# A change to a kernel

A Trainium2 kernel in raw Bass. Each change is traced through the code before it is run; then its result is given, and at the end why.

## The kernel

This version passes the check below. Parts that the changes do not touch are left out, as marked.

~~~python
from contextlib import ExitStack
import concourse.bass as bass
from concourse import mybir
F32 = mybir.dt.float32
BF16 = mybir.dt.bfloat16
I32 = mybir.dt.int32
ALU = mybir.AluOpType
ACT = mybir.ActivationFunctionType
AX = mybir.AxisListType
P = 128
EPS = 1e-5
NEG_BIG = -1.0e38
# ... lines 13 to 15 left out
STEPS = 8
TILES = STEPS * SUB
# ... lines 18 to 26 left out
class Shapes:
    def __init__(self, x, src, gat_W, w1, w2):
        self.N, self.D = x.shape
        self.E = src.shape[0]
        self.H = gat_W.shape[1]
# ... lines 32 to 46 left out
        self.BATCH = -(-(self.BLOCKS + self.NT) // STEPS)
        self.SG = -(-(self.BATCH * STEPS + STEPS) // P)
# ... lines 49 to 55 left out
class Core:
    def __init__(self, nc, ctx):
        self.nc, self.ctx = nc, ctx
        self.used = []
    def sem(self, name):
        self.used.append(self.nc.alloc_semaphore(name))
        return self.used[-1]
# ... lines 63 to 66 left out
    def sems(self, name, n):
        return [self.sem(f"{name}_{j}") for j in range(n)]
    def sb(self, ctx, name, shape, dt=F32):
        return ctx.enter_context(self.nc.sbuf_tensor(name, shape, dt))
    def ps(self, ctx, name, shape, dt=F32):
# ... lines 72 to 75 left out
    def __init__(self, eng, sem, start=0):
        self.eng, self.sem, self.n = eng, sem, start
# ... lines 78 to 85 left out
class RoundTable:
# ... lines 87 to 89 left out
    def fetch(self, i):
# ... lines 91 to 93 left out
        _, values = self.nc.values_load_multi_w_load_instructions(
            self.row[:, bass.ds(start + skip, n)], engines=(self.engine,), min_val=0, max_val=self.top,
# ... lines 96 to 98 left out
def staged(eng, steps, stages, depth, tables=()):
    def tick(i, j):
        for s, stage in stages:
            back, slot = (0, j - s) if j >= s else (1, j - s + depth)
            if not isinstance(i, int):
                stage(i - back, slot, i * depth + (j - s), False)
            elif 0 <= i * depth + j - s < steps:
                stage(i - back, slot, i * depth + j - s, i == back)
# ... lines 107 to 109 left out
    rounds = steps // depth
# ... lines 111 to 114 left out
    with eng.Fori(2, rounds) as i:
# ... lines 116 to 118 left out
    if any(lag for lag, _ in stages):
        fetch(rounds)
    for j in range(max(lag for lag, _ in stages)):
        tick(rounds, j)
# ... lines 123 to 126 left out
def setup(k, S, ins, C):
# ... lines 128 to 131 left out
    tr = k.sem("wfb_transposed")
    with ExitStack() as ctx:
# ... lines 134 to 141 left out
        def row(v):
            return v.rearrange("(a d) -> a d", a=1).partition_broadcast(P) if len(v.shape) == 1 else v
        loads = [
            *[(C.waug[:, t, 0:S.W - 1].rearrange("p (h c) -> p h c", c=S.HW)[:, :, 0:S.HD],
               ins["L0_gnn_W"][t * P:(t + 1) * P, :, :]) for t in range(2)],
            (att[:, 0, :], ins["L0_gnn_att_src"].rearrange("h d -> (h d)").partition_broadcast(P)),
            (att[:, 1, :], ins["L0_gnn_att_dst"].rearrange("h d -> (h d)").partition_broadcast(P)),
            (C.gat_bias[:, :], ins["L0_gnn_bias"].partition_broadcast(P)),
            (C.gamma[:, :], ins["L0_ffn_gamma"].partition_broadcast(P)),
            (C.beta[:, :], ins["L0_ffn_beta"].partition_broadcast(P)),
            (C.wr[:, :, :], ins["L0_ffn_Wr"].rearrange("(c p) n -> p c n", p=P)),
            (C.br[:, :], ins["L0_ffn_br"].partition_broadcast(P)),
            (wraw[:, 0, :], ins["L1_gnn_W_f"]),
            (wraw[:, 1, :], ins["L1_gnn_W_b"]),
            (C.gnn_bias[:, :], ins["L1_gnn_bias_param"].partition_broadcast(P)),
            (C.wg[:, :, :], ins["L1_ffn_gate_w"].rearrange("(c p) n -> p c n", p=P)),
            (C.bg[:, :], ins["L1_ffn_gate_b"].partition_broadcast(P)),
# ... lines 159 to 169 left out
        def _(dve):
# ... lines 171 to 176 left out
            c.mark(dve.tensor_copy(C.wiota[:, :], wi[:, :]))
            c.mark(dve.memset(C.ones[:, :], 1.0))
            c.mark(dve.memset(C.eps[:, :], EPS))
            c.mark(dve.memset(C.one[:, :], 1.0))
# ... lines 181 to 189 left out
            dve.wait_ge(tr, 1)
            c.link(dve.tensor_copy(C.wfb[:, :, :], pt[:, :, :].rearrange("p (c a) n -> p c (a n)", c=2)))
        @block.tensor
        def _(pe):
# ... lines 194 to 198 left out
            last.then_inc(tr, 1)
def project_nodes(k, S, C, tag, x_res, rhs, n_out, out_sb, xn_all=None, load_x=None, affine=None, zeroed=(), xn_rows=None):
# ... lines 201 to 214 left out
    with ExitStack() as ctx:
# ... lines 216 to 226 left out
        def tile_of(t, g, j):
            return t[:, bass.ds(g * GROUP + j, 1), :].rearrange("p a d -> p (a d)")
# ... lines 229 to 253 left out
        def _(dve):
            if load_x is not None:
                dve.wait_ge(xl, 1 + 16 * (S.NT // GROUP + 1))
            def group(g, first):
# ... lines 258 to 261 left out
                for j in range(GROUP):
                    dve.wait_ge(ln, at + (j + 1))
                    dve.nop(nofuse=True)
# ... lines 265 to 302 left out
        def _(act):
            def root(g):
# ... lines 305 to 307 left out
                else:
                    act.wait_ge(ln, g * ops + 2 * GROUP)
                    nc.scalar.activation(sd[:, :], mv[:, :, 1], ACT.Sqrt, bias=C.eps[:, 0:1]).then_inc(rt, 1)
# ... lines 311 to 380 left out
def edge_lists(k, S, ins, T):
# ... lines 382 to 391 left out
    with ExitStack() as ctx:
# ... lines 393 to 407 left out
        def cells(first, pitch, parts, groups):
            return bass.AP(tensor=dst.tensor, offset=first, ap=[[pitch, parts], [P * BLK, groups], [1, 1]])
# ... lines 410 to 443 left out
        def _(dve):
            c = Chain(dve, ch)
            def flat(t):
# ... lines 447 to 451 left out
            c.mark(dve.tensor_scalar(flat(hi_i), flat(si), P.bit_length() - 1, None, ALU.arith_shift_right))
            c.mark(dve.tensor_scalar(flat(sf), flat(si), float(S.ROWS - 1), None, ALU.min))
            c.mark(dve.tensor_copy(df[:, :, :], di[:, :, own]))
            dve.wait_ge(ch, 3)
            c.mark(dve.tensor_copy(hi[:, :], flat(hi_i)))
            c.mark(dve.scalar_tensor_tensor(out=lo[:, :], in0=flat(hi_i), scalar=-float(P), in1=flat(si),
                                            op0=ALU.mult, op1=ALU.add))
            c.mark(dve.scalar_tensor_tensor(out=flat(low), in0=flat(hi_i), scalar=-float(P), in1=flat(si),
# ... lines 460 to 462 left out
            dve.tensor_scalar(flat(fs), flat(fs), NEG_BIG, None, ALU.mult)
            c.mark(dve.tensor_scalar(flat(fe), flat(fe), NEG_BIG, None, ALU.mult))
class SourceCount:
    def __init__(self, k, S, C, T, ctx, out):
        self.S, self.C, self.T, self.out = S, C, T, out
# ... lines 468 to 484 left out
    def onehots(self, dve, t):
        if t >= 2:
            dve.wait_ge(self.cu, t - 1)
        at = slice(t * CH, (t + 1) * CH)
        for out, data, w in ((self.ohl, self.lo, P), (self.ohh, self.hi, self.S.NT)):
            shape = [P, CH // 2, w, 2]
            last = dve.tensor_tensor(out[:, t % 2, :, :, :],
                                     data[:, at].rearrange("p (u t) -> p u t", t=2).unsqueeze(2).to_broadcast(shape),
                                     self.io[:, 0:w, :].unsqueeze(1).to_broadcast(shape), ALU.is_equal)
        last.then_inc(self.co, 1)
# ... lines 495 to 503 left out
def edge_tables(k, S, C, ins, T):
    nc = k.nc
    NB, NJ, NQ, SG = S.BLOCKS, S.BATCHES, S.SUPER, S.SG
    GS = P // STEPS
# ... lines 508 to 518 left out
    sg = k.sems("step_rows_gathered", SG)
# ... lines 520 to 525 left out
    rg = k.sems("block_rows_gathered", NJ)
# ... lines 527 to 530 left out
    with ExitStack() as ctx:
        d0 = k.sb(ctx, "block_first", [1, NB], I32)
        d1 = k.sb(ctx, "block_last", [1, NB], I32)
        e0 = k.sb(ctx, "block_first_unit", [1, NB], I32)
        e1 = k.sb(ctx, "block_last_unit", [1, NB], I32)
        gf = k.sb(ctx, "group_first", [1, NB])
        gl_f = k.sb(ctx, "group_last", [1, NB])
        row = k.sb(ctx, "unit_rows", [1, 2, 2, NB])
        un = k.sb(ctx, "unit_counts", [1, NB])
        zero = k.sb(ctx, "unit_zero", [1, NB])
        wide = k.sb(ctx, "unit_rows_wide", [P, 2, 2, NB])
        cmp = k.sb(ctx, "unit_compare", [P, NB])
        junk = k.sb(ctx, "unit_junk", [P, NB])
# ... lines 544 to 548 left out
        sb = k.sb(ctx, "step_block", [P, SG])
# ... lines 550 to 578 left out
        half = -(-NB // 2)
        cuts = [(a, min(a + half, NB)) for a in (0, half)]
# ... lines 581 to 585 left out
        def _(sp):
            ends = dst[0:(NB - 1) * BLK].rearrange("(a b e) -> a b e", a=1, e=BLK)
            last = dst[(NB - 1) * BLK:S.E].rearrange("(a e) -> a e", a=1)
            sp.dma_start(d0[:, 0:NB - 1], ends[:, :, 0], allow_slow_non_contiguous=True).then_inc(ld, 16)
            sp.dma_start(d1[:, 0:NB - 1], ends[:, :, BLK - 1], allow_slow_non_contiguous=True).then_inc(ld, 16)
            sp.dma_start(d0[:, NB - 1:NB], last[:, 0:1]).then_inc(ld, 16)
            sp.dma_start(d1[:, NB - 1:NB], last[:, S.E - (NB - 1) * BLK - 1:]).then_inc(ld, 16)
# ... lines 593 to 597 left out
            for j in range(SG):
                sp.wait_ge(sd, j + 1)
                at = slice(j * P, (j + 1) * P)
                sp.dma_start(T.local[at, :], sl[:, j, :]).then_inc(sv, 16)
# ... lines 602 to 607 left out
                for m in range(GS):
                    for rows, own in ((T.idx, sx), (T.minus, sn)):
                        sp.dma_start(rows[j * GS + m, :, :],
                                     own[:, j, m * STEPS:(m + 1) * STEPS, :].rearrange("p k t -> p (k t)")).then_inc(xs, 16)
# ... lines 612 to 624 left out
        def _(pool):
# ... lines 626 to 629 left out
            for j in range(SG):
                pool.indirect_dma_start(
                    out=sr[:, j, :, :, :].rearrange("p a t e -> p (a t e)"), out_offset=None, in_=T.gat[:, :],
                    in_offset=bass.IndirectOffsetOnAxis(ap=sb_i[:, j:j + 1], axis=0)).then_inc(sg[j], 16)
            pool.wait_ge(bi, 1)
            for j in range(NJ):
                pool.indirect_dma_start(
                    out=vr[:, j, :, :].rearrange("p a e -> p (a e)"), out_offset=None, in_=T.gnn[:, :],
                    in_offset=bass.IndirectOffsetOnAxis(ap=bk_i[:, j:j + 1], axis=0)).then_inc(rg[j], 16)
        @block.vector
        def _(dve):
# ... lines 641 to 646 left out
            c.link(dve.tensor_scalar(rep[:, 1, :], C.wiota[0:UNITS, 0:1].to_broadcast([UNITS, P]), 0.0, None,
# ... lines 648 to 653 left out
            for m, shift in enumerate((P.bit_length() - 1, QUAD.bit_length() - 1)):
# ... lines 655 to 658 left out
                c.link(dve.tensor_tensor(row[:, m, 1, 0:NB - 1], gf[:, 1:NB], gl_f[:, 0:NB - 1], ALU.is_equal))
                c.mark(dve.tensor_scalar(un[:, 0:1], gl_f[:, 0:1], 1.0, None, ALU.add))
                c.link(dve.tensor_tensor(un[:, 1:NB], gl_f[:, 1:NB], gl_f[:, 0:NB - 1], ALU.subtract))
                c.link(dve.tensor_tensor(un[:, 1:NB], un[:, 1:NB], row[:, m, 1, 0:NB - 1], ALU.add))
                c.link(dve.tensor_tensor_scan(row[:, m, 0, :], zero[:, :], un[:, :], 0.0, ALU.add, ALU.add))
                dve.nop(nofuse=True).then_inc(rr, 1)
# ... lines 665 to 669 left out
            def place(m, groups, block_of, shared):
                for j in range(groups):
                    c.link(dve.tensor_scalar(cmp[:, :], wide[:, m, 0, :], kn[:, j:j + 1], 0.0, ALU.is_le, ALU.add,
                                             accum_out=block_of[:, j:j + 1]))
                    c.link(dve.tensor_tensor_reduce(out=junk[:, :], in0=cmp[:, :], in1=wide[:, m, 1, :], scale=1.0,
# ... lines 675 to 683 left out
            dve.nop(nofuse=True).then_inc(bs, 1)
# ... lines 685 to 690 left out
            dve.nop(nofuse=True).then_inc(bi, 1)
            count.table(dve)
            for j in range(SG):
# ... lines 694 to 700 left out
                for t in counted(j):
                    count.onehots(dve, t)
            for j in range(NJ):
                dve.wait_ge(rg[j], 16)
                dve.tensor_scalar(vr[:, j, 0, :], vr[:, j, 0, :], gc[:, j:j + 1], None, ALU.subtract).then_inc(cr, 1)
                for t in counted(SG + j):
                    count.onehots(dve, t)
# ... lines 708 to 765 left out
def gat_edges(k, S, C, T, acc):
    nc = k.nc
    H, HD, HW, W, NT = S.H, S.HD, S.HW, S.W, S.NT
    NB = S.BATCH
    RING = 4
    FEATS = W - 1
    TH = TILES * H
    PIECES = 3
    BANKS = 4
    PART = TILES // 4
    CHAIN = 9
    io = k.sem("gat_iota")
    cn = k.sem("gat_constants_ready")
    wt = k.sem("gat_windows_loaded")
# ... lines 780 to 789 stand in the diff
    vr = k.sem("gat_dst_terms_read")
    us = k.sem("gat_src_terms_packed")
    xt = k.sem("gat_src_terms_turned")
    ct = k.sem("gat_tile_totals_ready")
    cm = k.sem("gat_tile_totals_moved")
    cs = k.sem("gat_tile_carries_ready")
    ce = k.sem("gat_tile_carries_moved")
    mx = k.sem("gat_maxima_ready")
# ... lines 798 to 800 left out
    ms = k.sem("gat_messages_ready")
    rp = k.sem("gat_rescale_ready")
    rs = k.sem("gat_window_rescaled")
    sc = k.sem("gat_step_summed")
    ad = k.sem("gat_step_added")
    ch = k.sem("gat_exponent_chain")
    with ExitStack() as ctx:
        tab = k.sb(ctx, "gat_windows", [1, S.SG * P], I32)
# ... lines 809 to 817 stand in the diff
        tsel = k.sb(ctx, "gat_tile_select", [TH, TILES])
# ... lines 819 to 825 stand in the diff
        pp = k.sb(ctx, "gat_previous", [H, 1])
        car = k.sb(ctx, "gat_carries", [TH, 2])
        junk = k.sb(ctx, "gat_junk", [TH, 2, TILES])
        u = k.sb(ctx, "gat_src_terms", [P, TH])
        v = k.sb(ctx, "gat_dst_terms", [P, TILES, H])
        z = k.sb(ctx, "gat_sums", [P, 2 * TH + H])
        q = k.sb(ctx, "gat_exponents", [P, TH + H])
        f = k.sb(ctx, "gat_factors", [1, 2, H])
        pXM = k.ps(ctx, "gat_turned_ps", [P, 2, P])
        pX, pM = pXM[:, 0, :], pXM[:, 1, :]
        pW = k.ps(ctx, "gat_numerators_ps", [P, TILES, H])
        pV = k.ps(ctx, "gat_dst_terms_ps", [P, TILES, PIECES, H])
# ... lines 838 to 841 left out
        def until(eng, sem, value):
            if not isinstance(value, int) or value > 0:
                eng.wait_ge(sem, value)
        def rounds(eng, slot, tail):
            for n in range(RING):
                slot(n, 0, n)
            with eng.Fori(1, NB // RING) as i:
                for a in range(RING):
                    slot(i * RING + a, i, RING + a)
            for n in range(NB, NB + tail):
                slot(n, n // RING, n)
        def windows(engine, first, n):
            _, values = nc.values_load_multi_w_load_instructions(
                tab[0:1, bass.ds(first, n)], engines=(engine,), min_val=0, max_val=NT - 1,
                skip_runtime_bounds_check_because="the windows were clamped to their range when they were built")
            return values
# ... lines 858 to 863 stand in the diff
                    sp.wait_ge(ga[b], i * (16 * TILES))
                    sp.nop(nofuse=True)
                sp.dma_start(idx[:, b, :], T.idx[bass.ds(n, 1), :, :].rearrange("a p t -> p (a t)")).then_inc(li[b], 16)
                if a >= RING:
                    sp.wait_ge(oc, n - (RING - 1))
                    sp.nop(nofuse=True)
                sp.dma_start(tgt[:, b, :], T.minus[bass.ds(n, 1), :, :].rearrange("a p t -> p (a t)")).then_inc(lk[b], 16)
                if a >= RING:
                    sp.wait_ge(mx, n - (RING - 1))
                    sp.nop(nofuse=True)
                rows = T.flags[bass.ds(n * TILES, TILES), :]
# ... lines 875 to 885 stand in the diff
            pool.iota(sel_i[:, :], pattern=[[H, TILES]], base=0, channel_multiplier=-1).then_inc(io, 1)
            def slot(n, i, a):
                b = a % RING
                pool.wait_ge(li[b], i * 16 + 16)
                pool.nop(nofuse=True)
                if a >= RING:
                    pool.wait_ge(sc, n * STEPS - STEPS * (RING - 1))
                    pool.nop(nofuse=True)
                for t in range(TILES):
                    pool.indirect_dma_start(
                        out=g[:, b, t, :], out_offset=None, in_=T.h[:, :],
                        in_offset=bass.IndirectOffsetOnAxis(ap=idx[:, b, t:t + 1], axis=0)).then_inc(ga[b], 16)
# ... lines 898 to 904 stand in the diff
                nc.scalar.copy(u[:, :].rearrange("p (t h) -> p t h", h=H),
                               g[:, b, :, 0:FEATS].rearrange("p t (h c) -> p t h c", c=HW)[:, :, :, HD]).then_inc(us, 1)
            def numerators(k, a):
                b = a % RING
                act.wait_ge(eq, k + 1)
                nc.scalar.activation(pW[:, :, :].rearrange("p t h -> p (t h)"), q[:, 0:TH], ACT.Exp)
# ... lines 911 to 923 stand in the diff
                if a >= RING:
                    act.wait_ge(sc, n * STEPS - STEPS * (RING - 1))
                for t in range(TILES):
# ... lines 927 to 943 stand in the diff
            dve.wait_ge(io, 1)
            dve.tensor_copy(run[:, 0, 0:TILES], sel_i[:, :]).then_inc(cn, 1)
            dve.memset(cb[:, :, :, :], NEG_BIG).then_inc(cn, 1)
# ... lines 947 to 965 stand in the diff
                dve.wait_ge(xt, k + 1)
                dve.tensor_tensor_scan(run[:, 0, :], fl[:, b, 0, :], pX, NEG_BIG, ALU.add, ALU.max).then_inc(ch, 1)
                dve.tensor_tensor_scan(run[:, 1, ::-1], fl[:, b, 1, ::-1], pXM[:, 0, ::-1], NEG_BIG, ALU.add, ALU.max).then_inc(ch, 1)
                dve.wait_ge(ch, k * CHAIN + 2)
                dve.tensor_scalar(rhs[:, 0, :], tsel[:, :], run[:, 0, P - 1:P], None, ALU.mult)
                dve.tensor_scalar(rhs[:, 1, :], tsel[:, :], run[:, 1, 0:1], None, ALU.mult).then_inc(ct, 1)
            def carries(k, a):
# ... lines 973 to 984 left out
            def maxima(k, a):
                b = a % RING
                dve.wait_ge(ce, k + 1)
                for n in range(2):
                    dve.tensor_tensor_reduce(out=junk[:, n, :], in0=pH[:, A_CAR + n * TILES:A_CAR + (n + 1) * TILES],
                                             in1=tsel[:, :], scale=1.0, scalar=0.0, op0=ALU.mult, op1=ALU.add,
                                             accum_out=car[:, n:n + 1]).then_inc(ch, 1)
                dve.wait_ge(ch, k * CHAIN + 4)
                dve.tensor_tensor_scan(run[:, 0, :], fl[:, b, 0, :], pX, car[:, 0:1], ALU.add, ALU.max).then_inc(ch, 1)
                dve.wait_ge(ch, k * CHAIN + 5)
                dve.tensor_tensor_scan(run[:, 1, ::-1], fl[:, b, 1, ::-1], run[:, 0, ::-1], car[:, 1:2],
                                       ALU.add, ALU.max).then_inc(mx, 1)
            def exponents(k, a):
                dve.wait_ge(pv, k + 1)
                dve.tensor_reduce(v[:, :, :], pV[:, :, :, :].rearrange("p t s h -> p t h s"), AX.X, ALU.add).then_inc(vr, 1)
# ... lines 1000 to 1008 left out
                until(dve, ex, k)
# ... lines 1010 to 1019 left out
            def window(w):
                return acc[:, bass.ds(w, 1), :].rearrange("p a c -> p (a c)")
            def rescale(j, w):
                dve.wait_ge(rp, j + 1)
                until(dve, ad, j * STEPS)
# ... lines 1025 to 1027 left out
            def add(j, s, w):
                dve.wait_ge(sc, j * STEPS + (s + 1))
                if s:
                    dve.wait_ge(ad, j * STEPS + s)
# ... lines 1032 to 1034 left out
            def slot(n, i, a):
                chain, now, tail = 1 <= a <= NB, 2 <= a <= NB + 1, 3 <= a <= NB + 2
                h = STEPS // 2
                if now and tail:
                    w = windows(mybir.EngineType.DVE, (n - 3) * STEPS + h, STEPS)
                elif now:
                    w = [None] * h + list(windows(mybir.EngineType.DVE, (n - 2) * STEPS, h))
                elif tail:
                    w = windows(mybir.EngineType.DVE, (n - 3) * STEPS + h, h)
# ... lines 1044 to 1063 left out
                        add(n - 2, s, w[h + s])
                if now:
                    messages(n - 2, a - 2, 3)
                if chain:
                    exponents(n - 1, a - 1)
                if now:
                    for s in (2, 3):
                        add(n - 2, s, w[h + s])
# ... lines 1072 to 1080 stand in the diff
                pe.wait_ge(oc, j + 1)
                until(pe, rs, j)
                out = pH[:, A_RES:A_RES + FEATS].rearrange("p (h c) -> p h c", c=HW)
                first = o[0:1, a % RING, 0, :]
                pe.matmul(out, first, f[:, a % 2, :].unsqueeze(2).to_broadcast([1, H, HW]), start=True, stop=False)
                pe.matmul(out, first, minus[:, :].rearrange("p (h c) -> p h c", c=HW), start=False, stop=True).then_inc(rp, 1)
            def turn_terms(k):
                pe.wait_ge(us, k + 1)
                until(pe, mx, k)
                until(pe, eq, k)
# ... lines 1091 to 1095 left out
            def move_carries(k, a):
                pe.wait_ge(cs, k + 1)
                until(pe, eq, k)
                for n in range(2):
                    pe.matmul(pH[:, A_CAR + n * TILES:A_CAR + (n + 1) * TILES], eselT[:, :],
                              cb[:, a % 2, n, n:n + TILES], start=True, stop=True)
                pe.transpose(pH[0:1, A_PREV:A_PREV + H], pp[:, :], C.ident[0:H, 0:H]).then_inc(ce, 1)
            def turn_maxima(k):
                pe.wait_ge(mx, k + 1)
                pe.transpose(pM, run[:, 1, :], C.ident[:, :]).then_inc(mt, 1)
            def scatter(j, a, s):
                b = a % RING
                if s % 2 == 0:
                    pe.wait_ge(ms, j * 4 + (s // 2 + 1))
                if s == 0:
                    pe.wait_ge(oc, j + 1)
                until(pe, ad, j * STEPS + (s + 1 - BANKS))
                for t in range(SUB):
# ... lines 1114 to 1124 stand in the diff
            def slot(n, i, a):
                chain, now, tail = 1 <= a <= NB, 2 <= a <= NB + 1, 3 <= a <= NB + 2
                h = STEPS // 2
                if a < NB:
                    w = windows(mybir.EngineType.PE, n * STEPS, STEPS)
                if now:
                    factors(n - 2, a - 2)
                if chain:
# ... lines 1133 to 1137 left out
                    move_totals(n - 1)
                if now:
                    for s in (0, 1):
                        scatter(n - 2, a - 2, s)
                if chain:
                    move_carries(n - 1, a - 1)
                    turn_maxima(n - 1)
                if now:
# ... lines 1146 to 1152 stand in the diff
            rounds(pe, slot, 3)
def gat_finish(k, S, C, acc, x_res, x_dram):
    nc = k.nc
    NT, H, HD, HW, D = S.NT, S.H, S.HD, S.HW, S.D
    NG = NT // GROUP
    FEATS = S.W - 1
    xm = k.sem("residual_pad_clear")
    xl = k.sems("residual_x_loaded", 2)
# ... lines 1161 to 1167 left out
        last = NG - 1
# ... lines 1169 to 1203 left out
def zero_fill(eng, bufs, zf, sem):
    n = 0
    for buf in bufs:
        flat = buf.rearrange("(p r) d -> p (r d)", p=P)
        for at in range(0, flat.shape[1], ZCOLS):
            w = min(ZCOLS, flat.shape[1] - at)
            eng.dma_start(flat[:, at:at + w], zf[:, 0:w]).then_inc(sem, 16)
            n += 16
    return n
def gnn_split(k, S, C, T, z, x_res, zb3):
# ... lines 1214 to 1221 left out
    zs = k.sems("zf_pieces_stored", 2)
# ... lines 1223 to 1290 left out
def gnn_dense(k, S, C, T, z, x_res, zb3, acc):
    nc = k.nc
    NT, NQ, NC = S.NT, S.SUPER, PAIRS
# ... lines 1294 to 1304 left out
    cl = k.sems("codes_loaded", SLOTS)
# ... lines 1306 to 1315 left out
    zg = k.sems("front_rows_gathered", 2)
    with ExitStack() as ctx:
# ... lines 1318 to 1332 left out
        py = k.ps(ctx, "back_ps", [P, 512])
# ... lines 1334 to 1336 left out
        def until(eng, sem, value):
            if not isinstance(value, int) or value > 0:
                eng.wait_ge(sem, value)
        def supersteps(eng, slot, tail):
            for q in range(BODY):
                slot(q, 0, q)
            with eng.Fori(1, NQ // BODY) as i:
                for a in range(BODY):
                    slot(i * BODY + a, i, BODY + a)
            for q in range(NQ // BODY * BODY, NQ + tail):
                slot(q, q // BODY, q)
# ... lines 1348 to 1351 left out
        def _(sp):
# ... lines 1353 to 1357 left out
            def turn(q):
                sp.wait_ge(ae, NC * (q + 1))
                if q:
                    sp.wait_ge(te, 16 * q)
                if q >= SLOTS:
                    sp.wait_ge(yf, CHUNKS * ((q - SLOTS) // 2 + 1))
                sp.dma_start_transpose(AV[:, q % SLOTS, :].rearrange("p (h n) -> p h n", h=NT),
                                       AT[:, q % 2, :, :].rearrange("p h v -> p (h v)")).then_inc(te, 16)
            for q in range(SLOTS - 1):
                load(q)
            for q in range(NQ):
                if q + SLOTS - 1 < NQ:
                    load(q + SLOTS - 1)
                turn(q)
        @block.gpsimd
        def _(pool):
            pool.iota(i2_i[:, :], pattern=[[1, 2 * P]], base=0, channel_multiplier=0).then_inc(io, 1)
            pool.iota(pat_i[:, :, :], pattern=[[1, NT], [NT, QUAD]], base=0, channel_multiplier=0).then_inc(io, 1)
            for s in range(NQ):
# ... lines 1377 to 1379 left out
                pool.indirect_dma_start(
                    out=zfv[:, s % SLOTS, :], out_offset=None, in_=T.zf3[:, :],
                    in_offset=bass.IndirectOffsetOnAxis(ap=C.vnode[:, s:s + 1], axis=0)).then_inc(zg[r % 2], 16)
        @block.vector
        def _(dve):
# ... lines 1385 to 1392 left out
            def onehots(q, r, k, c):
                n = c // DUO % SLOTS
                if c == 0:
                    dve.wait_ge(cl[k % SLOTS], r * 16 + 16)
                until(dve, bu, q * NC + (c + DUO - DUO * SLOTS))
                at = slice(2 * HITS * c, 2 * HITS * (c + DUO))
                for out, table, w, a in ((ol, io_b, P, 1), (oj, pat, CW, 0)):
                    shape = [P, QUADS, w, HITS]
                    last = dve.tensor_tensor(out[:, n, :, :, :],
                                             ct[:, k % SLOTS, a, at].rearrange("p (u t) -> p u t", t=HITS).unsqueeze(2)
                                             .to_broadcast(shape),
                                             table[:, :, :].unsqueeze(1).to_broadcast(shape), ALU.is_equal)
                last.then_inc(oh, 1)
            def add_front(q, k, c):
# ... lines 1407 to 1410 left out
                until(dve, ya, f - (CHUNKS - 1) if k >= 5 else 0)
                dve.tensor_tensor(yfT[:, at:at + CN], yfT[:, at:at + CN], pf[:, n, 0:CN], ALU.add).then_inc(ya, 1)
            def sum_back(q, k):
                n = (k - 1) % 2
                dve.wait_ge(yb, q)
                until(dve, mg, q - 2)
                dve.tensor_scalar(mrg[:, n, :], i2[:, :], C.vlocal[:, bass.ds(q - 1, 1)], None, ALU.is_equal)
                dve.tensor_reduce(ybv[:, n, :], py[:, 0:3 * P].rearrange("p (s f) -> p f s", s=3), AX.X,
                                  ALU.add).then_inc(yr, 1)
            def add_back(q, k):
                w = dve.value_load(C.swin[0:1, bass.ds(q - 2, 1)], min_val=0, max_val=NT - 1)
                dve.wait_ge(mg, q - 1)
                until(dve, md, q - 2)
                rows = acc[:, bass.ds(w, 2), :].rearrange("p a f -> p (a f)")
# ... lines 1425 to 1432 left out
            def slot(q, r, k):
                for c in range(NC):
                    if k < NQ and c % DUO == 0:
                        onehots(q, r, k, c)
# ... lines 1437 to 1440 left out
            supersteps(dve, slot, 4)
        @block.scalar
        def _(act):
            act.wait_ge(io, 7)
            def slot(q, r, k):
# ... lines 1446 to 1453 left out
            supersteps(act, slot, 0)
        @block.tensor
        def _(pe):
            pe.wait_ge(io, 7)
            def build(q, k, c):
# ... lines 1459 to 1461 left out
                until(pe, ae, q * NC + (c - 1))
# ... lines 1463 to 1467 left out
            def back(q, k, g):
                if g == 0:
                    pe.wait_ge(ae, q * NC)
                    until(pe, yr, q - 1)
# ... lines 1472 to 1477 left out
            def merge(q, k):
                pe.wait_ge(yr, q - 1)
                until(pe, md, q - 2)
# ... lines 1481 to 1484 left out
            def front(q, r, k, c):
# ... lines 1486 to 1490 left out
                until(pe, ya, q * HALF + ((c - 1) // 2 - 3 * HALF - 1))
# ... lines 1492 to 1497 left out
            def slot(q, r, k):
# ... lines 1499 to 1507 left out
            supersteps(pe, slot, 3)
def gnn_finish(k, S, C, T, z, acc, x_res):
# ... lines 1510 to 1513 left out
    xl = k.sems("residual_loaded", NT // GROUP)
# ... lines 1515 to 1561 left out
def route(k, S, C, tag, tok, logits, bias, choices, n_exp, capacity, src_of, dst_of, weight, gtab):
    nc = k.nc
    NT, X = S.NT, n_exp
# ... lines 1565 to 1574 left out
    RING = 4
    with ExitStack() as ctx:
        lg = k.sb(ctx, f"{tag}_logits", [P, NT, X])
        t0 = k.sb(ctx, f"{tag}_t0", [P, NT, X])
        pv = k.sb(ctx, f"{tag}_pv", [P, NT, X])
# ... lines 1580 to 1602 left out
        ot = k.sb(ctx, f"{tag}_onehot_tile", [P, RING, tiles])
# ... lines 1604 to 1616 left out
        def _(dve):
            c = Chain(dve, ch)
            tt, ts = dve.tensor_tensor, dve.tensor_scalar
            c.link(tt(lg[:, :, :], logits[:, :, :], over(bias[:, :]), ALU.add))
            c.link(dve.memset(zero[:, :], 0.0))
            c.link(ts(valid[:, :], C.wiota[:, :], float(S.N) - 0.5, None, ALU.is_lt))
# ... lines 1623 to 1629 left out
            if choices == 2:
                first_of(lg, mx[:, 0, :], mk[:, 0, :, :])
                c.link(dve.tensor_copy(pv[:, :, :], lg[:, :, :]))
                c.link(ts(t0[:, :, :], mk[:, 0, :, :], 2.0 * NEG_BIG, None, ALU.mult))
                c.link(tt(pv[:, :, :], pv[:, :, :], t0[:, :, :], ALU.add))
                c.link(dve.tensor_reduce(mx[:, 1, :], pv[:, :, :], AX.X, ALU.max))
                first_of(pv, mx[:, 1, :], mk[:, 1, :, :])
                c.link(tt(dd[:, :], mx[:, 1, :], mx[:, 0, :], ALU.subtract))
                dve.nop(nofuse=True).then_inc(ex, 1)
# ... lines 1639 to 1643 left out
            else:
                c.link(tt(pv[:, :, :], lg[:, :, :], wide(mx[:, 0, :]), ALU.subtract))
                dve.nop(nofuse=True).then_inc(ex, 1)
# ... lines 1647 to 1649 left out
                c.link(tt(pv[:, :, :], pos[:, :, :], wide(dd[:, :]), ALU.mult))
                c.link(dve.tensor_reduce(mx[:, 0, :], pv[:, :, :], AX.X, ALU.max))
                first_of(pv, mx[:, 0, :], mk[:, 0, :, :])
# ... lines 1653 to 1655 left out
            dve.nop(nofuse=True).then_inc(mr, 1)
# ... lines 1657 to 1677 left out
            for n in range(choices):
# ... lines 1679 to 1698 left out
                c.link(ts(own[:, n, :], C.wiota[:, :], float(n * S.ROWS + 1), None, ALU.add))
            for m in range(choices * NT):
# ... lines 1701 to 1704 left out
                ts(ot[:, m % RING, :], C.iota[:, 0:tiles], hi[:, n, i:i + 1], own[:, n, i:i + 1],
# ... lines 1706 to 1709 left out
            c.link(ts(spare[:, :], C.iota[:, 0:tiles], float(P), C.wiota[:, 0:1], ALU.mult, ALU.add))
# ... lines 1711 to 1718 left out
        def _(act):
# ... lines 1720 to 1722 left out
            else:
                nc.scalar.activation(pos[:, :, :], pv[:, :, :], ACT.Exp).then_inc(eo, 1)
        @block.tensor
        def _(pe):
            pe.wait_ge(mr, 1)
            flat = both[:, :, :].rearrange("p n x -> p (n x)")
            pe.matmul(pk[:, 0:NT * X], C.upper[:, :], flat, start=True, stop=True)
            pe.matmul(pt[:, 0:NT * X], C.ones[:, :], flat, start=True, stop=True).then_inc(rk, 1)
            for m in range(choices * NT):
                pe.wait_ge(oh, m + 1)
                pe.matmul(pi[:, :], ol[:, m % RING, :], ot[:, m % RING, :], start=m == 0,
                          stop=m == choices * NT - 1).then_inc(ou, 1)
def experts(k, S, C, tag, tok, groups, F, func, xn, y, src_of, dst_of, w1, b1, w2, b2, expert_of):
# ... lines 1736 to 1739 left out
    wl = k.sems(f"{tag}_weights_loaded", 2)
    xl = k.sems(f"{tag}_rows_loaded", 2)
# ... lines 1742 to 1747 left out
    ys = k.sems(f"{tag}_out_stored", 2)
    with ExitStack() as ctx:
# ... lines 1750 to 1759 left out
        py = k.ps(ctx, f"{tag}_out_ps", [P, 2, 512])
        block = ctx.enter_context(nc.Block())
        @block.sync
        def _(sp):
            def load(i, b, t, first):
                e = expert_of(sp, t)
                if not first:
                    sp.wait_ge(yc, (t - 1) * Q)
                    sp.nop(nofuse=True)
                sp.dma_start(w1s[:, b, :, :], w1[bass.ds(e, 1), :, :].rearrange("a (c p) f -> p (a c) f", p=P)).then_inc(wl[b], 16)
                sp.dma_start(b1s[:, b, :], b1[bass.ds(e, 1), :].rearrange("a (p c) -> p (a c)", p=P)).then_inc(wl[b], 16)
                sp.dma_start(w2s[:, b, :, :], w2[bass.ds(e, 1), :, :].rearrange("a (p c) d -> p (a c) d", p=P)).then_inc(wl[b], 16)
                sp.dma_start(b2s[:, b, :], b2[bass.ds(e, 1), :].rearrange("a d -> (a d)").partition_broadcast(P)).then_inc(wl[b], 16)
            staged(sp, groups, [(0, load)], 2)
        @block.gpsimd
        def _(pool):
            def take(t):
                if t >= 2:
                    pool.wait_ge(tp, 2 * (t - 1))
                for q in range(Q):
                    pool.indirect_dma_start(
                        out=xr[:, t % 2, q, :], out_offset=None, in_=xn[:, :],
                        in_offset=bass.IndirectOffsetOnAxis(ap=src_of[:, t * Q + q:t * Q + q + 1], axis=0)).then_inc(xl[t % 2], 16)
            def put(t):
                pool.wait_ge(yc, (t + 1) * Q)
                for q in range(Q):
                    pool.indirect_dma_start(
                        out=y[:, :], out_offset=bass.IndirectOffsetOnAxis(ap=dst_of[:, t * Q + q:t * Q + q + 1], axis=0),
# ... lines 1788 to 1796 left out
        def _(pe):
            def turn(i, b, t, first):
                pe.wait_ge(xl[b], i * (16 * Q) + 16 * Q)
                if not (first and b == 0):
                    pe.wait_ge(tc, t * 2)
                for c in range(2):
                    for q in range(Q):
                        last = pe.transpose(px[:, c, q * P:(q + 1) * P], xr[:, b, q, c * P:(c + 1) * P], C.ident[:, :])
                    last.then_inc(tp, 1)
# ... lines 1806 to 1824 left out
            staged(pe, groups, [(1, hidden), (0, turn), (1, outs)], 2)
        @block.scalar
        def _(act):
            def hidden(i, b, t, first):
                for f in range(FC):
# ... lines 1830 to 1832 left out
                    nc.scalar.activation(hT[:, f, :], ph[:, f % 2, 0:tok], func, bias=b1s[:, b, f:f + 1]).then_inc(hc, 1)
# ... lines 1834 to 1849 left out
def combine(k, S, tag, choices, weight, rows, x_res, guard, out):
# ... lines 1851 to 1853 left out
    gt = k.sems(f"{tag}_rows_taken", parts)
# ... lines 1855 to 1858 left out
    with ExitStack() as ctx:
# ... lines 1860 to 1894 left out
        def _(act):
            for g in range(parts):
                act.wait_ge(gt[g], 16 * choices)
                for n in range(choices):
                    for i in range(g * GROUP, (g + 1) * GROUP):
                        last = nc.scalar.activation(y[:, n, i, :], y[:, n, i, :], ACT.Copy, scale=weight[:, n, i:i + 1])
# ... lines 1901 to 1925 left out
def gnn_moe_kernel(nc, ins, out):
    S = Shapes(ins["x"], ins["src"], ins["L0_gnn_W"], ins["L0_ffn_W1"], ins["L1_ffn_w1"])
    NT, D, H = S.NT, S.D, S.H
    with ExitStack() as top:
        k = Core(nc, top)
        C, T = Namespace(), Namespace()
        C.ident = k.sb(top, "ident", [P, P])
        C.ones = k.sb(top, "ones", [P, P])
        C.iota = k.sb(top, "iota", [P, P])
        C.upper = k.sb(top, "upper", [P, P])
        C.lower = k.sb(top, "lower", [P, P])
        C.wiota = k.sb(top, "wiota", [P, NT])
        C.eps = k.sb(top, "eps", [P, 1])
        C.one = k.sb(top, "one", [P, 1])
        C.waug = k.sb(top, "w_aug", [P, 2, D + 2 * H])
        C.wfb = k.sb(top, "w_fb", [P, 2, D])
        C.wr = k.sb(top, "w_router", [P, 2, S.NX1])
        C.wg = k.sb(top, "w_gate", [P, 2, S.NX2])
        C.br = k.sb(top, "b_router", [P, S.NX1])
        C.bg = k.sb(top, "b_gate", [P, S.NX2])
        C.gat_bias = k.sb(top, "gat_bias", [P, D])
        C.gnn_bias = k.sb(top, "gnn_bias", [P, D])
        C.gamma = k.sb(top, "gamma", [P, D])
        C.beta = k.sb(top, "beta", [P, D])
        C.in_deg = k.sb(top, "in_deg", [P, NT])
        C.out_deg = k.sb(top, "out_deg", [P, NT])
        C.dinv = k.sb(top, "inv_root_degrees", [P, 2, NT])
        C.vnode = k.sb(top, "vrow_nodes", [P, S.SUPER], I32)
        C.vlocal = k.sb(top, "vrow_local", [P, S.SUPER])
        C.swin = k.sb(top, "super_window", [1, S.SUPER], I32)
        T.h = k.dram("h_rows", [NT * P, S.W])
        T.x = k.dram("residual_rows", [NT * P, D])
        T.zf3 = k.dram("zf_piece_rows", [NT * P, 3 * P], BF16)
        T.gnn = k.dram("gnn_block_rows", [S.BG * P, 2 * BLK])
        T.gat = k.dram("gat_block_rows", [S.BG * P, 4 * BLK])
        T.idx = k.dram("gat_batch_sources", [S.SG * P // STEPS, P, TILES], I32)
        T.minus = k.dram("gat_batch_minus_targets", [S.SG * P // STEPS, P, TILES])
        T.local = k.dram("gat_step_targets", [S.SG * P, BLK], BF16)
        T.flags = k.dram("gat_tile_flags", [S.SG * P * SUB, 2 * P])
        T.least = k.dram("gat_tile_least", [2, S.SG * P * SUB])
        T.window = k.dram("gat_step_windows", [S.SG * P], I32)
        T.hi = k.dram("source_his", [P, S.BG * BLK], BF16)
        T.lo = k.dram("source_los", [P, S.BG * BLK], BF16)
        T.group = k.dram("unit_groups", [S.BATCHES * P])
        T.codes = k.dram("unit_codes", [S.BATCHES * P // UNITS, P, 4 * UNITS], BF16)
        T.xn = k.dram("normal_rows", [S.ROWS, D])
        T.y1 = k.dram("moe1_rows_out", [2 * S.ROWS + S.G1 * TOK1, D])
        T.y2 = k.dram("moe2_rows_out", [S.ROWS + S.G2 * TOK2, D])
# ... lines 1974 to 1990 left out
        def moe(tag, tok, rhs, bias, choices, X, capacity, affine, groups, F, func, y, w, guard, store):
            with ExitStack() as ctx:
# ... lines 1993 to 1996 left out
                with ExitStack() as inner:
# ... lines 1998 to 2000 left out
                    route(k, S, C, tag, tok, logits, bias, choices, X, capacity, src_of, dst_of, weight, gtab)
                per = groups // X
                if capacity is None:
                    def expert_of(eng, t):
                        return eng.value_load(gtab[0:1, bass.ds(t, 1)], min_val=0, max_val=X - 1)
# ... lines 2006 to 2022 left out
        moe("moe2", TOK2, C.wg, C.bg, 1, S.NX2, S.CAP, None, S.G2, S.F2, ACT.Relu, T.y2,
# ... lines 2024 to 2043 left out
~~~

## The check

Each version is built for the chip and then run in the instruction-level simulator with its race detector on. The run must end, and the outputs must be finite and agree with the reference within bounds. A version can fail by a data race, a semaphore race, a deadlock, NaN or inf, wrong values, a read of memory that it has not written, or a refusal by the build. The simulator fills memory that was never written with NaN and refuses most reads of bytes that still belong to an earlier tile. The race detector takes semaphore waits and drains, with what follows from them, as order. Queue order serves between TensorE's matmuls and transposes, except in the row-tile case below; on another engine it does not order a compute instruction's write after an earlier compute instruction's read, whatever the distance. It also counts as data races, when nothing orders them, two engines on one PSUM bank and 32-partition quadrant, reads included; two matmuls from different row tiles of one tiling mode into one bank and quadrant; and two Pool instructions in which different Q7 cores both read or both write the same 16 partitions, the cores being counted from each operand's start partition. A wait on an engine's compute instruction covers its earlier compute instructions. Most reads of SBUF or PSUM bytes last written under another tensor's name are refused, padding included.

## Change 1, to the kernel above

~~~diff
--- before.py
+++ after.py
@@ -780,10 +780,9 @@
     li = k.sems("gat_sources_loaded", RING)
     lk = k.sems("gat_minus_targets_loaded", RING)
     lg = k.sems("gat_flags_loaded", RING)
-    lt = k.sems("gat_targets_loaded", 2)
     ga = k.sems("gat_rows_gathered", RING)
-    ot = k.sem("gat_onehot_T_ready")
-    ab = k.sem("gat_distances_ready")
+    ot = k.sem("gat_onehot_bf_ready")
+    tr = k.sem("gat_onehot_turned")
     od = k.sem("gat_onehot_distances_ready")
     oc = k.sem("gat_onehot_ready")
     pv = k.sem("gat_dst_terms_ready")
@@ -809,9 +808,9 @@
         idx = k.sb(ctx, "gat_sources", [P, RING, TILES], I32)
         fl = k.sb(ctx, "gat_flags", [TH, RING, 2, P])
         lst = k.sb(ctx, "gat_least", [H, RING, 2, TILES])
-        loc = k.sb(ctx, "gat_targets", [P, 2, TILES * P], BF16)
+        ob = k.sb(ctx, "gat_onehot_bf", [P, TILES, P], BF16)
         g = k.sb(ctx, "gat_rows", [P, RING, TILES, W])
-        oT = k.sb(ctx, "gat_onehot_T", [P, TILES, P], BF16)
+        oT = k.sb(ctx, "gat_onehot_T", [P, 2, TILES, P], BF16)
         o = k.sb(ctx, "gat_onehot", [P, RING, TILES, P])
         tgt = k.sb(ctx, "gat_minus_targets", [P, RING, TILES])
         sel_i = k.sb(ctx, "gat_select_int", [P, TILES], I32)
@@ -819,7 +818,6 @@
         esel = k.sb(ctx, "gat_head_select", [TH, H])
         eselT = k.sb(ctx, "gat_head_select_T", [H, TH])
         minus = k.sb(ctx, "gat_minus_one", [1, FEATS])
-        nodes = k.sb(ctx, "gat_minus_node", [P, 1])
         run = k.sb(ctx, "gat_running", [TH, 2, P])
         rhs = k.sb(ctx, "gat_tile_totals", [TH, 2, TILES])
         cb = k.sb(ctx, "gat_tile_carries", [H, 2, 2, TILES + 1])
@@ -858,6 +856,12 @@
         @block.sync
         def _(sp):
             sp.dma_start(tab[:, :], T.window.rearrange("(b k) -> b k", b=1)).then_inc(wt, 16)
+            def turn(n, a):
+                sp.wait_ge(ot, n + 1)
+                sp.nop(nofuse=True)
+                until(sp, pv, n - 1)
+                sp.nop(nofuse=True)
+                sp.dma_start_transpose(oT[:, a % 2, :, :], ob[:, :, :].rearrange("p t n -> p (t n)")).then_inc(tr, 16)
             def slot(n, i, a):
                 b = a % RING
                 if a >= RING:
@@ -875,11 +879,7 @@
                 sp.dma_start(fl[:, b, :, :].rearrange("p a e -> p (a e)"), rows.unsqueeze(1).to_broadcast([TILES, H, 2 * P]))\
                   .then_inc(lg[b], 16)
                 sp.dma_start(lst[:, b, :, :], T.least[:, bass.ds(n * TILES, TILES)].partition_broadcast(H)).then_inc(lg[b], 16)
-                if a >= 2:
-                    sp.wait_ge(ot, n - 1)
-                    sp.nop(nofuse=True)
-                sp.dma_start(loc[:, b % 2, :], T.local[bass.ds(n * STEPS, STEPS), :].rearrange("k e -> (k e)").partition_broadcast(P))\
-                  .then_inc(lt[b % 2], 16)
+                turn(n, a)
             rounds(sp, slot, 0)
         @block.gpsimd
         def _(pool):
@@ -898,7 +898,7 @@
             rounds(pool, slot, 0)
         @block.scalar
         def _(act):
-            act.wait_ge(cn, 7)
+            act.wait_ge(cn, 6)
             def src_terms(k, i, a):
                 b = a % RING
                 act.wait_ge(ga[b], i * (16 * TILES) + 16 * TILES)
@@ -911,13 +911,6 @@
                 nc.scalar.activation(g[:, b, :, 0:FEATS].rearrange("p t (h c) -> p t h c", c=HW)[:, :, :, HD],
                                      q[:, 0:TH].rearrange("p (t h) -> p t h", h=H), ACT.Exp)
                 nc.scalar.activation(f[:, a % 2, :], q[0:1, TH:TH + H], ACT.Exp).then_inc(ex, 1)
-            def turned_onehots(n, i, a):
-                act.wait_ge(lt[a % 2], (i * 2 + a % RING // 2) * 16 + 16)
-                until(act, pv, n)
-                flat = oT[:, :, :].rearrange("p t e -> p (t e)")
-                nc.scalar.activation(loc[:, a % 2, :], loc[:, a % 2, :], ACT.Abs, bias=nodes[:, 0:1]).then_inc(ab, 1)
-                act.wait_ge(ab, n + 1)
-                nc.scalar.activation(flat, loc[:, a % 2, :], ACT.Relu, bias=C.one[:, 0:1], scale=-1.0).then_inc(ot, 1)
             def onehots(n, i, a):
                 b = a % RING
                 act.wait_ge(lk[b], i * 16 + 16)
@@ -927,17 +920,20 @@
                     last = nc.scalar.activation(o[:, b, t, :], C.iota[:, :], ACT.Abs, bias=tgt[:, b, t:t + 1])
                 last.then_inc(od, 1)
                 act.wait_ge(od, n + 1)
+                until(act, tr, n * 16)
                 flat = o[:, b, :, :].rearrange("p t e -> p (t e)")
+                nc.scalar.activation(ob[:, :, :].rearrange("p t n -> p (t n)"), flat, ACT.Relu, bias=C.one[:, 0:1],
+                                     scale=-1.0).then_inc(ot, 1)
                 nc.scalar.activation(flat, flat, ACT.Relu, bias=C.one[:, 0:1], scale=-1.0).then_inc(oc, 1)
             def slot(n, i, a):
                 if 1 <= a <= NB:
                     src_terms(n - 1, i - (1 if a % RING == 0 else 0), a - 1)
-                if a < NB:
-                    turned_onehots(n, i, a)
+                if a == 0:
+                    onehots(0, 0, 0)
+                if a + 1 < NB:
+                    onehots(n + 1, i + (1 if a % RING == RING - 1 else 0), a + 1)
                 if 1 <= a <= NB:
                     numerators(n - 1, a - 1)
-                if a < NB:
-                    onehots(n, i, a)
             rounds(act, slot, 1)
         @block.vector
         def _(dve):
@@ -947,19 +943,18 @@
             dve.memset(z[:, :], 0.0).then_inc(cn, 1)
             dve.memset(q[:, :], 0.0).then_inc(cn, 1)
             dve.memset(minus[:, :], -1.0).then_inc(cn, 1)
-            dve.tensor_scalar(nodes[:, :], C.wiota[:, 0:1], -1.0, None, ALU.mult).then_inc(cn, 1)
             dve.memset(acc[:, :, :], 0.0).then_inc(cn, 1)
-            dve.wait_ge(cn, 7)
+            dve.wait_ge(cn, 6)
             dve.tensor_scalar(tsel[:, :], run[:, 0, 0:TILES], 0.0, None, ALU.is_le).then_inc(cn, 1)
             dve.tensor_scalar(run[:, 1, 0:TILES], run[:, 0, 0:TILES], -float(H), None, ALU.is_gt).then_inc(cn, 1)
+            dve.wait_ge(cn, 8)
+            dve.tensor_tensor(tsel[:, :], tsel[:, :], run[:, 1, 0:TILES], ALU.mult).then_inc(cn, 1)
             dve.wait_ge(cn, 9)
-            dve.tensor_tensor(tsel[:, :], tsel[:, :], run[:, 1, 0:TILES], ALU.mult).then_inc(cn, 1)
-            dve.wait_ge(cn, 10)
             dve.tensor_reduce(esel[:, :], C.ident[:, :].rearrange("p (t h) -> p h t", h=H), AX.X, ALU.add).then_inc(cn, 1)
             dve.wait_ge(wt, 16)
+            dve.wait_ge(cn, 11)
+            dve.tensor_copy(eselT[:, :], pXM[0:H, 0, :]).then_inc(cn, 1)
             dve.wait_ge(cn, 12)
-            dve.tensor_copy(eselT[:, :], pXM[0:H, 0, :]).then_inc(cn, 1)
-            dve.wait_ge(cn, 13)
             def totals(k, i, a):
                 b = a % RING
                 dve.wait_ge(lg[b], i * 32 + 32)
@@ -1072,9 +1067,9 @@
             rounds(dve, slot, 3)
         @block.tensor
         def _(pe):
-            pe.wait_ge(cn, 11)
+            pe.wait_ge(cn, 10)
             pe.transpose(pXM[0:H, 0, :], esel[:, :], C.ident[:, :]).then_inc(cn, 1)
-            pe.wait_ge(cn, 13)
+            pe.wait_ge(cn, 12)
             pe.wait_ge(wt, 16)
             def factors(j, a):
                 pe.wait_ge(ex, j + 1)
@@ -1114,11 +1109,11 @@
                     last = pe.matmul(po[:, s % BANKS, 0:W], o[:, b, s * SUB + t, :], g[:, b, s * SUB + t, :],
                                      start=t == 0, stop=t == SUB - 1)
                 last.then_inc(sc, 1)
-            def dst_terms(n, w):
-                pe.wait_ge(ot, n + 1)
+            def dst_terms(n, a, w):
+                pe.wait_ge(tr, n * 16 + 16)
                 until(pe, vr, n)
                 for t in range(TILES):
-                    last = pe.matmul(pV[:, t, :, :].rearrange("p s h -> p (s h)"), oT[:, t, :],
+                    last = pe.matmul(pV[:, t, :, :].rearrange("p s h -> p (s h)"), oT[:, a % 2, t, :],
                                      C.adst[:, bass.ds(w[t // SUB], 1), :].rearrange("p a h -> p (a h)"),
                                      start=True, stop=True)
                 last.then_inc(pv, 1)
@@ -1146,7 +1141,7 @@
                     for s in (2, 3):
                         scatter(n - 2, a - 2, s)
                 if a < NB:
-                    dst_terms(n, w)
+                    dst_terms(n, a, w)
                 if now:
                     for s in (h, h + 1):
                         scatter(n - 2, a - 2, s)
~~~

### Trace

1. The hunks, in diff order.
   - Semaphores: `lt` and `ab` go, `tr` ("gat_onehot_turned") arrives, and `ot` now means that the bf16 one-hot is ready.
   - SBUF: `loc` [P, 2, TILES*P] bf16 goes, and `ob` [P, TILES, P] bf16 arrives as a single buffer. `oT` gains a dimension of 2, and `nodes` goes.
   - SP: `turn(n, a)` issues a DMA transpose from `ob` to `oT[:, a % 2]`, and the `T.local` load goes.
   - ACT: the first `cn` wait becomes 6 and `turned_onehots` goes. `onehots` waits on `tr` and writes `ob`. The slot runs `onehots` one batch ahead.
   - DVE and PE: the `cn` thresholds fall by one.
   - PE: `dst_terms` waits on `tr` and reads `oT[:, a % 2]`.

2. `cn` counts. The DVE increments are the copy 1, `cb` 2, `z` 3, `q` 4, `minus` 5 and `acc` 6, and it then waits for 6. `tsel` and `run` give 7 and 8, the product after `wait_ge(cn, 8)` gives 9, and `esel` gives 10. PE waits for 10 and its transpose gives 11. DVE waits for 11 and `eselT` gives 12. PE and DVE then wait for 12. Each threshold equals a full count with a single possible next writer, so the renumbering closes.

3. Space. TH is 128, since `esel` reduces the 128-wide `C.ident` viewed as `(t h)`. Removing the two `loc` halves gives back 2*TILES*P bf16 per partition. One `ob` and one more `oT` slot take the same amount, and `nodes` is freed, so there is no growth.

4. Does the transpose produce the right operand? `ob` is [edge, t, node] with value relu(1-|node-target|). The destination is `oT` as [node, t, edge]. `gnn_dense` uses the same form, `"p (h n) -> p h n"` from `"p h v -> p (h v)"`. The dtype is 2 bytes, there are 128 partitions, the issuer is SP and the destination is SBUF. The Trainium skill's DMA page requires exactly these. PE needs node as contraction and edge as output row, which matches. Who writes `ob`? ACT does, before `ot`. This closes.

5. Can two transposes overlap, or can `tr` be met by mixed increments? Transpose n waits for `ot >= n+1`. ACT raises that only after `until(act, tr, n * 16)`, so transpose n-1 has landed fully. For n=0 there is no wait, for n=1 it is 16 and for n=9 it is 144. Only one transpose is in flight, so `tr` is sound. `ob` is rewritten for batch n only after transpose n-1 has read it.

6. Reuse of `oT`. Transpose n writes slot n%2, whose last reader is `dst_terms(n-2)`. `until(sp, pv, n - 1)` is satisfied after it: n=2 waits for 1 and n=9 waits for 8. `dst_terms(n)` waits for `tr >= 16n+16`. Both directions are ordered.

7. Middle-trip dependencies, ACT slot n=9. `src_terms(8)` needs the gathers of 8. `onehots(10)` needs `lk` of 10, which SP issues in slot 10 after `turn(9)`. `turn(9)` needs `ot >= 10`, raised in ACT slot 8, and `pv >= 8`, raised by PE in slot 7. `onehots(10)` also needs `sc >= 10*8-24 = 56`, which is all scatters through batch 6 and belongs to PE slot 8. PE slot 8 needs `ex` 7 from `numerators(6)` in ACT slot 7, and `us` 8 from ACT slot 8. No cycle appears mid-stream.

8. The two ACT instructions inside `onehots`. The lines are: `nc.scalar.activation(ob[...], flat, ACT.Relu, ...).then_inc(ot, 1)`, then `nc.scalar.activation(flat, flat, ACT.Relu, ...).then_inc(oc, 1)`. The first reads all of `o[:, b]`, and the second writes all of `o[:, b]`. Does anything order that write after that read? The waits in front are `od >= n+1`, which covers the Abs writes, and `tr >= 16n`, which covers the preceding batch's transpose. Both stand before the `ob` instruction. Between the two activations there is no `wait_ge(ot, ...)`, no drain and no wait that implies `ot`.

9. Could queue order close it? Among compute instructions, the check takes queue order only between TensorE's matmuls and transposes, except in the row-tile case. On another engine it does not order a write after an earlier read, whatever the distance. The Trainium skill's ScalarE page states that back-to-back ACTIVATEs overlap by about 93 ns, so the second does not start from an idle engine. For n=0 the read covers `o[:, 0]` with TILES*128 fp32 elements per partition, and the write covers the same bytes. The second activation reading its own input is harmless. The conflict is the first instruction's read against the second's write. It occurs in batch 0 and in every later batch, on every schedule.

10. The old block had no such pair. `onehots` had one in-place Relu after `od`, and `turned_onehots` had `wait_ge(ab, n + 1)` between its two passes. In `numerators`, two activations read `q` and write elsewhere, so no write falls on a read there.

11. The last trip. `rounds` passes `a` as `RING + a`, so 4..7 inside the `Fori`. With n=NB-1, a is 7, and `if a + 1 < NB` tests 8 < NB, not n+1 < NB. For NB above 8 the last trip calls `onehots(NB, NB//RING, 8)`, which waits for `lk[0] >= 16*(NB/4)+16`. SP's `rounds(sp, slot, 0)` supplies only 16*(NB/4). ACT would then stop before `numerators(NB-2)`. For NB = 8 the guard is exact. The value of `S.BATCH` depends on input sizes that are left out, so this hang is likely but not settled.

12. Other removed waits. The `lt` wait went with the `loc` load. The `ot` wait that guarded `loc` reuse has no remaining object. `act.until(pv, n)` guarded `oT`, and SP's `pv` wait takes over that task. `C.one` and `C.iota` are unchanged.

13. Weighing. The unordered read and in-place write of `o[:, b]` is certain and arises in the first batch. The possible hang comes only at the last loop trip and needs NB above 8. The forecast is that the race detector reports the data race between the two ACT Relu instructions first.

Verdict before the run: it fails with a data race (chance of passing: 4 in 100).

### Result

The version deadlocked.

~~~text
DeadlockException: Deadlock detected!
simulate(): machine quiescent with 9 timeline(s) still parked — deadlock:
  The program has branches, so an instruction said to be still to come may never run.
  Core 0: ACT is stuck at I-18195 (FusedRegOps, just before kernel.py:920): gat_minus_targets_loaded_0 (Sem118) is 416 and must be >= 432. Everything found on this core that adds to it has run; SP I-4100 (DMACopy, kernel.py:874) is the last in program order.
  Core 0: SP is stuck at I-7409 (EventSemaphore, just before kernel.py:1176): barrier_Pool_Activation_PE_DVE_SP_release (Sem97) is 0 and must be >= 1. PL I-7412 (EventSemaphore, just before kernel.py:1166) would add 4, but comes 1 instruction after I-7411, where PL is stuck; 15 more instructions would add to it.
  Core 0: PL is stuck at I-7411 (EventSemaphore, just before kernel.py:1166): barrier_Pool_Activation_PE_DVE_SP_gather (Sem96) is 1 and must be >= 4. PE I-7404 (Drain, just after kernel.py:1109) would add 1, but comes 60 instructions after I-7311, where PE is stuck; 62 more instructions would add to it.
  Core 0: DVE is stuck at I-5942 (TensorScalarPtr, kernel.py:962): gat_src_terms_turned (Sem137) is 103 and must be >= 104. PE I-7317 (Matmult, kernel.py:1086) would
~~~

## Trying a fix

Step 11 found it: ACT's 432 against 416 on `lk[0]` is `i * 16 + 16` at i = 26, so `NB` is 104 and `onehots(104, 26, 8)` ran. DVE, at 103 of 104, follows from it. Step 8's unordered pair on `o[:, b]` is mended too.

~~~diff
--- before.py
+++ after.py
@@ -925,15 +925,14 @@
                 nc.scalar.activation(ob[:, :, :].rearrange("p t n -> p (t n)"), flat, ACT.Relu, bias=C.one[:, 0:1],
                                      scale=-1.0).then_inc(ot, 1)
+                act.wait_ge(ot, n + 1)
                 nc.scalar.activation(flat, flat, ACT.Relu, bias=C.one[:, 0:1], scale=-1.0).then_inc(oc, 1)
             def slot(n, i, a):
-                if 1 <= a <= NB:
-                    src_terms(n - 1, i - (1 if a % RING == 0 else 0), a - 1)
-                if a == 0:
-                    onehots(0, 0, 0)
-                if a + 1 < NB:
-                    onehots(n + 1, i + (1 if a % RING == RING - 1 else 0), a + 1)
-                if 1 <= a <= NB:
-                    numerators(n - 1, a - 1)
-            rounds(act, slot, 1)
+                if 2 <= a <= NB + 1:
+                    src_terms(n - 2, i - (1 if a % RING < 2 else 0), a - 2)
+                if a < NB:
+                    onehots(n, i, a)
+                if 2 <= a <= NB + 1:
+                    numerators(n - 2, a - 2)
+            rounds(act, slot, 2)
         @block.vector
         def _(dve):
~~~

The shifted slot keeps ACT's order, `src_terms(k)`, `onehots(k + 2)`, `numerators(k)`, but the loop ends with `onehots(103)`, and two tail slots finish batches 102 and 103 with i = 25. The wait on `ot` orders the in-place Relu after the read. No semaphore or space is added, and the failing run shows no earlier cycle. The remaining risk is a race or wrong values, such as the transpose's layout, that the deadlock hid. Chance of passing: 83 in 100.

The patched version passed the check.

The run confirms that the shifted slot ends the deadlock; nothing ran on a chip. It cures the fault and keeps the work one batch ahead. The wait on `ot` was not tested alone, and no message names the `o[:, b]` pair, so its need under the check is not proven. It gives up any overlap of the two Relu passes. The printed `if q + SLOTS - 1 < NQ:` in `gnn_dense` also looks ahead, but its `for q in range(NQ):` gives the guard the true index.

## Why change 1 failed

A wait needs an increment that the program issues: this rule comes from the code. Before the change, `if a < NB:` with `onehots(n, i, a)` asked only for the slot's own batch, which SP loads. The folded index did no harm there, because every batch in the loop is real and the tail passes the true batch number. A chip would hang too; the Trainium skill's hang-debugging page lists unsatisfiable waits as a cause.

The trace in hindsight. Step 11 found the fault exactly, including the stop before `numerators(NB-2)`. It then left it as "likely but not settled", and step 13 ranked it second. Only NB = 8 escapes among sizes that enter the loop. Printed code hinted at more, without proving it: `SG` divides `BATCH * STEPS + STEPS` by 128 and is looped over in many places, and NB = 8 would make `Fori(1, NB // RING)` a single trip.

Step 9 had the two Relu passes over `o[:, b]` conflict "on every schedule", and step 13 called that "certain". Steps 8 and 9 are right that no printed wait separates them, and under the check's stated rule the pair looks reportable. Yet the failing run passed through many batches and reported a deadlock, not this race. The patched version orders the pair, so its pass does not show that the order was needed. "Certain" was more than the runs bear out, and the pair's effect on a chip is not settled here. The overlap quoted from the ScalarE page does not show that the second write overtakes the first read.

Three details were also wrong, without effect on the forecast. Step 4's "exactly these" was too strong: the rule for the partitions is a multiple of 16, and 32-byte alignment, which the step did not check, is required too. Step 7 put all scatters through batch 6 in PE slot 8, but the printed lines of that slot issue only s = 0 to 5 of batch 6, so the last two likely fall to a later slot. Step 10 counted two activations that read `q` in `numerators`; there are three, and none of them writes `q`.

To carry over. When a software-pipelined slot gains a look-ahead, evaluate its guard on the last dynamic-loop trip with the index actually passed. A look-ahead guard on a folded index can let in a batch that the producer never loads.
